# Strip-end merge and output path reworked to a feature-major layout, with the residual and bias added on the tensor engine

A Trainium2 kernel in raw Bass, reviewed for correctness before it was run.

## The reference

~~~python
import numpy as np
import jax
import jax.numpy as jnp
def _softmax(x, axis=-1):
    return jax.nn.softmax(x, axis=axis)
def _gelu(x):
    return jax.nn.gelu(x, approximate=True)
def _silu(x):
    return jax.nn.silu(x)
def _sigmoid(x):
    return jax.nn.sigmoid(x)
def _layernorm(x, axis=-1, eps=1e-5):
    m = jnp.mean(x, axis=axis, keepdims=True)
    v = jnp.var(x, axis=axis, keepdims=True)
    return (x - m) / jnp.sqrt(v + eps)
def _scatter_add(tgt, idx, src, axis=0):
    return tgt.at[idx].add(src)
def _segment_sum(src, seg, n):
    return jax.ops.segment_sum(src, seg, n)
kernel_name = 'mk_adj_preln_d2_adj_64_a04720'
def setup_inputs(seed: int = 0):
    np.random.seed(seed)
    _w = jnp.asarray
    def _rec_inputs():
        import jax
        import jax.numpy as jnp
        _gk = jax.random.key(seed)
        x = -0.000929 + 1 * jax.random.normal(jax.random.fold_in(_gk, 1), (8192, 64), jnp.float32)
        _a = jax.random.bernoulli(jax.random.fold_in(_gk, 2), 0.00195312, (8192, 8192))
        _a = jnp.logical_or(_a, jnp.eye(8192, dtype=bool))
        _af = _a.astype(jnp.float32)
        _af = _af * jax.random.uniform(jax.random.fold_in(_gk, 3), (8192, 8192), jnp.float32, 0.05, 1)
        adj = _af
        return x, adj
    x, adj = _rec_inputs()
    def _L0_gnn_setup():
        import jax, jax.numpy as jnp
        import numpy as np
        N = 16384
        F = 64
        O = 64
        key = jax.random.key(seed)
        k1, k2, k3 = jax.random.split(key, 3)
        features = jax.random.normal(k1, (N, F), dtype=jnp.float32)
        adj = jax.random.uniform(k2, (N, N), dtype=jnp.float32)
        W = jax.random.normal(k3, (O, 2 * F), dtype=jnp.float32)
        return {'features': features, 'adj': adj, 'W': W}
    _L0_gnn_all = _L0_gnn_setup()
    _L0_gnn_in = {k: v for k, v in _L0_gnn_all.items() if k in ('W', )}
    del _L0_gnn_all
    def _L1_gnn_setup():
        import jax, jax.numpy as jnp
        import numpy as np
        N, D_IN, D_OUT = (8192, 64, 64)
        MAX_NEIGH = 100
        DECAY = 0.5
        key = jax.random.key(seed)
        k1, k2, k3, k4 = jax.random.split(key, 4)
        stdv = 1.0 / np.sqrt(D_OUT)
        inputs = {'input': jax.random.normal(k1, (N, D_IN), dtype=jnp.float32), 'adj': jax.random.randint(k2, (N, N), 0, 2).astype(jnp.float32), 'weight': jax.random.uniform(k3, (D_IN, D_OUT), minval=-stdv, maxval=stdv, dtype=jnp.float32), 'bias': jax.random.uniform(k4, (D_OUT,), minval=-stdv, maxval=stdv, dtype=jnp.float32)}
        return inputs
    _L1_gnn_all = _L1_gnn_setup()
    _L1_gnn_in = {k: v for k, v in _L1_gnn_all.items() if k in ('weight', 'bias', )}
    del _L1_gnn_all
    return {
        "x": x,
        "adj": adj,
        "L0_gnn_W": _L0_gnn_in["W"],
        "L1_gnn_weight": _L1_gnn_in["weight"],
        "L1_gnn_bias": _L1_gnn_in["bias"],
    }
def reference(x, adj, L0_gnn_W, L1_gnn_weight, L1_gnn_bias):
    import jax
    import jax.numpy as jnp
    def _L0_gnn_ref(features, adj, W):
        import jax, jax.numpy as jnp
        import numpy as np
        N = 16384
        F = 64
        O = 64
        deg = jnp.sum(adj, axis=1, keepdims=True)
        neigh = adj @ features / (deg + 1.0)
        data = jnp.concatenate([features, neigh], axis=-1)
        return data @ W.T
    def _L1_gnn_ref(input, adj, weight, bias):
        import jax, jax.numpy as jnp
        import numpy as np
        N, D_IN, D_OUT = (8192, 64, 64)
        MAX_NEIGH = 100
        DECAY = 0.5
        support = input @ weight
        mask = (adj != 0).astype(support.dtype)
        rank = jnp.cumsum(mask, axis=1)
        deg = rank[:, -1:]
        k = jnp.minimum(deg, float(MAX_NEIGH))
        pos = rank - (deg - k)
        w = mask * jnp.where(pos > 0, DECAY ** (k - pos), 0.0)
        out = w @ support + bias
        return out
    h = jnp.maximum(_layernorm(x, axis=-1), 0.0)
    x = x + _L0_gnn_ref(h, adj, L0_gnn_W)
    h = jnp.maximum(_layernorm(x, axis=-1), 0.0)
    x = x + _L1_gnn_ref(h, adj, L1_gnn_weight, L1_gnn_bias)
    return x
_drawn_inputs = setup_inputs
def setup_inputs(seed=0):
    import zlib
    import numpy as np
    out = dict(_drawn_inputs(seed))
    spreads = {}
    factors = {'L1_gnn_bias': 4.366}
    for name, (base, spread) in spreads.items():
        noise = np.random.default_rng([zlib.crc32(name.encode()), seed]).standard_normal(out[name].shape)
        drawn = base * np.exp(spread * noise) if base else spread * noise
        out[name] = jnp.asarray(drawn.astype(out[name].dtype))
    for name, factor in factors.items():
        out[name] = (out[name] * factor).astype(out[name].dtype)
    return out
~~~

## The kernel before

This version passed the check below.

Parts that the change does not touch are left out, as marked.

~~~python
from contextlib import ExitStack
import concourse.bass as bass
from concourse import mybir
ALU = mybir.AluOpType
ACT = mybir.ActivationFunctionType
AX_X = mybir.AxisListType.X
RMAX = bass.bass_isa.ReduceOp.max
F32 = mybir.dt.float32
BF16 = mybir.dt.bfloat16
F16 = mybir.dt.float16
U8 = mybir.dt.uint8
I16 = mybir.dt.int16
P = 128
F = 64
CHUNK = 512
STRIP = 2 * CHUNK
TILES = STRIP // P
GROUP = 4
SLOTS = 4
SUMS_AT = 2
MERGE_AT = 3
MAX_NEIGH = 100
EPS = 1e-5
SUPPORT_SCALE = 512.0
LO_SCALE = 2048.0
CODE_UNIT = 128.0
UNSCALE = 2.0 ** (127 - MAX_NEIGH) / SUPPORT_SCALE
PE_SUMS = 2
SQUARES_FROM = 2
DVE_SHARE = 2560
def build_program(nc, x_t, adj_t, w_t, weight, bias, out_t):
# ... lines 32 to 50 left out
    BLOCK_TILES = GROUP * SLOTS
# ... lines 52 to 57 left out
    codes = nc.dram_tensor("codes", (strips * groups, P, GROUP * STRIP), U8, kind="Internal").ap()
    adj_groups = adj_t.rearrange("s g p c -> (s g) p c")
    with ExitStack() as ctx:
        def sb(name, shape, dt):
            return ctx.enter_context(nc.sbuf_tensor(name, shape, dt))
        def psum(name):
            return ctx.enter_context(nc.psum_tensor(name, [P, CHUNK], F32))
        def sem(name):
            return ctx.enter_context(nc.semaphore(name))
# ... lines 67 to 80 left out
        partial_t = sb("partial_t", [P, STRIP], F32)
        t_a = sb("t_a", [P, TILES, F], F32)
        t_b = sb("t_b", [P, TILES, F], F32)
        t_c = sb("t_c", [P, TILES, F], F32)
        st = sb("st", [P, 11, 16], F32)
        ident = sb("ident", [P, P], F32)
        ones = sb("ones", [P, F], F32)
        half_ones = sb("half_ones", [P, 2], F32)
        here = sb("here", [P, P], BF16)
        carry = sb("carry", [P, P], BF16)
        zeros = sb("zeros", [P, CHUNK], BF16)
        w1 = sb("w1", [P, 2, F], F32)
        w2 = sb("w2", [P, 2, F], F32)
        wn = sb("wn", [P, 2, F], F32)
        merge = sb("merge", [P, F], F32)
        bias_bc = sb("bias_bc", [P, F], F32)
        wm = sb("wm", [P, 8], F32)
        pe_sums = w_direct[:].rearrange("p a c -> p (a c)").bitcast(F32)[:, 0:CHUNK]
        rank_ps = [psum("rank_a"), psum("rank_b")]
        l0_ps = psum("l0")
        tr_ps = psum("tr")
        agg_ps = psum("agg")
        sup_ps = psum("sup")
        part_ps = ctx.enter_context(nc.psum_tensor("part", [P, STRIP], F32))
        lin_ps = tr_ps[:]
        deg_ps = sup_ps[:, 0:TILES]
        x_in = [sem(f"x_in{q}") for q in range(len(pieces))]
        par_in = sem("par_in")
# ... lines 109 to 111 left out
        code_in = [sem(f"code_in{g}") for g in range(SLOTS)]
        out_done = [sem(f"out_done{half}") for half in range(2)]
        last_done = sem("last_done")
        sp_waits = sem("sp_waits")
# ... lines 116 to 124 left out
        deg_added = sem("deg_added")
        h_moved = sem("h_moved")
        rank_done = sem("rank_done")
        part_used = sem("part_used")
        relu_done = sem("relu_done")
        l0_done = sem("l0_done")
        neigh_ready = sem("neigh_ready")
        deg_ready = sem("deg_ready")
        ht_ps = sem("ht_ps")
        agg_done = sem("agg_done")
        ht_ready = sem("ht_ready")
        lin_done = sem("lin_done")
        h1_ready = sem("h1_ready")
        h1t_ps = sem("h1t_ps")
        h1t_ready = sem("h1t_ready")
        sup_done = sem("sup_done")
        hi_done = sem("hi_done")
        res_ready = sem("res_ready")
        lo_done = sem("lo_done")
        part_ready = sem("part_ready")
        part_done = sem("part_done")
        var_ready = sem("var_ready")
        std_ready = sem("std_ready")
        own_done = sem("own_done")
        dve_step = sem("dve_step")
        dec_dve = sem("dec_dve")
        dec_act = sem("dec_act")
        l1_done = sem("l1_done")
        o_act = sem("o_act")
        o_dve = sem("o_dve")
        fin_ps = sem("fin_ps")
        y_ready = sem("y_ready")
        feat_o = [neigh_t, deg_part[:, 0:CHUNK]]
        def mask_at(g, k):
            return mask[:, g % 2, k, :]
        LN_STEPS = 9
        def temporaries(count):
            room = support[:].rearrange("p t f -> p (t f)").bitcast(F32)
            return [room[:, q * count * F:(q + 1) * count * F].rearrange("p (t f) -> p t f", f=F) for q in range(2)]
        block = ctx.enter_context(nc.Block())
        @block.sync
        def _(sp):
            def wait(semaphore, count):
                sp.wait_ge(semaphore, count)
                sp.sem_inc(sp_waits, 1)
            for q, (t0, t1) in enumerate(pieces):
                sp.dma_start(x_all[:, t0:t1, :], x_t[:, t0:t1, :]).then_inc(x_in[q], 16)
                if 1 <= q <= SLOTS:
                    sp.dma_start(adj[:, q - 1, :], adj_groups[q - 1]).then_inc(adj_in[q - 1], 16)
            sp.wait_ge(consts, 1)
            for half in range(2):
                rows = slice(half * F, half * F + F)
                sp.dma_start(w1[rows, half, :], w_t[0:F, :]).then_inc(par_in, 16)
                sp.dma_start(w2[rows, half, :], w_t[F:2 * F, :]).then_inc(par_in, 16)
                sp.dma_start(wn[rows, half, :], weight).then_inc(par_in, 16)
            sp.dma_start(bias_bc[:], bias.partition_broadcast(P)).then_inc(par_in, 16)
            def load_block(s, b):
                for g in range(SLOTS):
# ... lines 183 to 192 left out
            with sp.Fori(1, strips) as s:
                load_block(s, 0)
                wait(ht_ps, s)
                sp.dma_start(h_strip[:], h_all[:, bass.ds(s * TILES, TILES), :]).then_inc(hs_in, 16)
                loop(sp, 1, blocks, lambda b: load_block(s, b))
            total = strips * groups
# ... lines 199 to 227 left out
            sp.wait_ge(y_ready, strips)
            sp.dma_start(out_t[:, last * TILES:, :], t_a[:] if last % 2 == 0 else t_c[:]).then_inc(last_done, 16)
            sp.wait_ge(last_done, 16)
        @block.gpsimd
        def _(pool):
            steps = [0]
            def link(ins):
                steps[0] += 1
                ins.then_inc(pool_chain, 1)
                pool.wait_ge(pool_chain, steps[0])
            def diagonal(t, value, base):
                link(nc.gpsimd.affine_select(out=t, in_=t, compare_op=ALU.not_equal, fill=value, base=base,
                                             pattern=[[-1, t.shape[1]]], channel_multiplier=1))
# ... lines 241 to 264 left out
            for half in range(2):
                pool.wait_ge(out_done[half], 16 * ((strips - half) // 2))
        @block.tensor
        def _(pe):
            def rank(s, b, g, k, first, start):
# ... lines 270 to 273 left out
                for c in range(2):
# ... lines 275 to 281 left out
                    nc.tensor.matmul(rank_ps[c][:], here[:], mask_at(g, k)[:, cols], start=start, stop=True,
                                     skip_group_check=True).then_inc(rank_done, 1)
            def l0(s, b, g, k, first, start, opening_sums):
                n = s * groups + b * SLOTS + g
# ... lines 286 to 290 left out
                for c in range(2):
                    cols = slice(k * STRIP + c * CHUNK, k * STRIP + (c + 1) * CHUNK)
                    if opening_sums and g < PE_SUMS:
                        ins = nc.tensor.matmul(agg_ps[F * c:F * c + F, :], ones[:], adj[:, g, cols],
                                               start=g == 0 and k == 0, stop=True, skip_group_check=True)
                        if g == PE_SUMS - 1 and k == GROUP - 1 and c == 1:
                            ins.then_inc(pe_sums_done, 1)
                    ins = nc.tensor.matmul(l0_ps[F * c:F * c + F, :], h_slot[:, g, GROUP - 1 - k, :],
                                           adj[:, g, cols], start=start, stop=True, skip_group_check=True)
                if k == GROUP - 1:
                    ins.then_inc(l0_done, 1)
            def in_half(t):
                return slice((t % 4) * P, (t % 4 + 1) * P)
            def in_pair(t):
                return slice((t // 2) * P, (t // 2 + 1) * P)
            def transposes(nodes):
                for t in range(0, TILES, 2):
                    ins = nc.tensor.matmul(tr_ps[:, in_pair(t)], nodes[:, t:t + 2, :].rearrange("p t f -> p (t f)"), ident[:],
                                           start=True, stop=True)
                return ins
            def pair_products(out, matrix):
                for t in range(0, TILES, 2):
                    ins = nc.tensor.matmul(out[:, t * F:(t + 2) * F], feat_t[:, in_pair(t)],
                                           matrix[:].rearrange("p a f -> p (a f)"), start=True, stop=True)
                return ins
            def end_products(s):
                pe.wait_ge(hs_in, 16 * s)
                ins = transposes(h_strip)
                ins.then_inc(ht_ps, 1)
                pe.wait_ge(neigh_ready, s)
                for t in range(TILES // 2):
                    both = agg_ps[:].rearrange("p (half t f) -> p half t f", half=2, f=F)[:, :, t, :]
                    ins = nc.tensor.matmul(both, neigh_t[:, in_half(t)], w2[:], start=True, stop=True)
                ins.then_inc(agg_done, 1)
            def end_linear(s):
                pe.wait_ge(deg_ready, s)
                if not isinstance(s, int) or s > 1:
                    pe.wait_ge(res_ready, s - 1)
                if isinstance(s, int) and s == 1:
                    pe.wait_ge(pe_sums_ready, 1)
                for t in range(TILES):
                    nc.tensor.matmul(deg_ps[:, t:t + 1], deg_part[:, t * P:(t + 1) * P], ones[:, 0:1],
                                     start=True, stop=True, skip_group_check=True)
                    if isinstance(s, int) and s == 1:
                        nc.tensor.matmul(deg_ps[:, t:t + 1], pe_sums[:, in_half(t)], half_ones[:, t // 4:t // 4 + 1],
                                         start=False, stop=True, skip_group_check=True)
                pe.wait_ge(ht_ready, s)
                ins = pair_products(lin_ps, w1)
                ins.then_inc(lin_done, 1)
            def end_h1t(s):
                pe.wait_ge(h1_ready, s)
                ins = transposes(t_c)
                ins.then_inc(h1t_ps, 1)
            def end_support(s):
                pe.wait_ge(h1t_ready, s)
                ins = pair_products(sup_ps, wn)
                ins.then_inc(sup_done, 1)
            def end_partial(s):
                pe.wait_ge(part_ready, s)
                for t in range(TILES):
                    ins = nc.tensor.matmul(tr_ps[:, t * F:(t + 1) * F], partial_t[:, t * P:(t + 1) * P], merge[:],
                                           start=True, stop=True)
                ins.then_inc(part_done, 1)
            end_at = {(0, 0): [end_products], (0, 2): [end_linear], (2, 1): [end_h1t], (2, 3): [end_support, end_partial]}
            def clear_direct():
                for c in range(2):
                    nc.tensor.matmul(part_ps[:, c * CHUNK:(c + 1) * CHUNK], zeros[:, 0:P], zeros[:],
                                     start=True, stop=True, skip_group_check=True).then_inc(part_used, 1)
            def l1_direct(s, b, g, k, opening):
                step = 2 * (GROUP * (s * groups + b * SLOTS + g) + k)
                parts = support_of(b * -BLOCK_TILES + (tiles - 1 - g * GROUP - k))
                for c in range(2):
                    cols = slice(c * CHUNK, (c + 1) * CHUNK)
                    if opening and c == 0:
                        pe.wait_ge(part_ready, s)
                    pe.wait_ge(relu_done, step + c + 1)
                    ins = nc.tensor.matmul(part_ps[:, cols], parts, w_direct[:, k % 2, cols],
                                           start=opening, stop=True, skip_group_check=True)
                ins.then_inc(part_used, 1)
            def support_of(tile):
                return support[:, bass.ds(tile, 1), :].rearrange("p a f -> p (a f)")
            def sweep_block(s, b, first, start, direct=False, open_direct=False):
                for g in range(SLOTS):
# ... lines 374 to 383 left out
            for s0, s1, direct, _, _ in runs:
                def strip(s):
# ... lines 386 to 388 left out
                    if direct:
                        pe.wait_ge(lo_done, s)
                        sweep_block(s, blocks - direct, False, False, True, True)
                        loop(pe, blocks - direct + 1, blocks, lambda b: sweep_block(s, b, False, False, True))
# ... lines 393 to 395 left out
                if s0 == 0:
                    pe.wait_ge(par_in, 16 * 7)
            o_ps = [[rank_ps[0][:], rank_ps[1][:]], [part_ps[:, 0:CHUNK], part_ps[:, CHUNK:STRIP]]]
            end_late = {0: [end_linear], 7: [end_h1t], 9: [end_support, end_partial]}
            def product_group(s, b, g, stored, before, start):
# ... lines 401 to 405 left out
                for k in reversed(range(GROUP)):
                    tile = b * BLOCK_TILES + (tiles - stored * BLOCK_TILES + g * GROUP + (GROUP - 1 - k))
                    for c in range(2):
                        ins = nc.tensor.matmul(o_ps[s % 2][c], support_of(tile),
                                               w[:, k * STRIP + c * CHUNK:k * STRIP + (c + 1) * CHUNK],
                                               start=start and g == 0 and k == GROUP - 1, stop=True,
                                               skip_group_check=True)
                ins.then_inc(l1_done, 1)
            def product_block(s, b, stored, before, start):
                if start and s == 1:
                    pe.wait_ge(part_ready, strips)
                elif start:
                    pe.wait_ge(o_act, s - 1)
                    pe.wait_ge(o_dve, s - 1)
                for g in range(SLOTS):
                    product_group(s, b, g, stored, before, start)
                    if start and g == MERGE_AT:
                        merge_parts(s)
            def merge_parts(s):
                pe.wait_ge(o_act, s)
                pe.wait_ge(o_dve, s)
                for t in range(TILES):
                    ins = nc.tensor.matmul(agg_ps[:, t * F:(t + 1) * F], feat_o[t // 4][:, (t % 4) * P:(t % 4 + 1) * P],
                                           merge[:], start=True, stop=True)
                ins.then_inc(fin_ps, 1)
            pe.wait_ge(relu_done, 2 * tiles * strips)
            pe.wait_ge(lo_done, strips - 1)
            end_products(strips)
            for m in range(groups):
                if m == groups - TILES // GROUP:
                    pe.wait_ge(lo_done, strips)
                product_group(0, m // SLOTS, m % SLOTS, blocks, 0, m == 0)
                for part in end_late.get(m, []):
                    part(strips)
            for s in range(1, strips):
                product_block(s, 0, stored_in[s], stored_before[s], True)
                loop(pe, 1, stored_in[s], lambda b: product_block(s, b, stored_in[s], stored_before[s], False))
            merge_parts(strips)
        @block.scalar
        def _(act):
            def relu(s, b, g, k):
                n = s * groups + b * SLOTS + g
                step = 2 * (GROUP * n + k)
                for c in range(2):
                    act.wait_ge(rank_done, step + c + 1)
                    nc.scalar.activation(code[:, g, k, c * CHUNK:(c + 1) * CHUNK], rank_ps[c][:], ACT.Relu
                                         ).then_inc(relu_done, 1)
            def relu_direct(s, b, g, k, direct, before):
# ... lines 454 to 456 left out
                for c in range(2):
                    act.wait_ge(rank_done, step + c + 1)
                    nc.scalar.activation(w_direct[:, k % 2, c * CHUNK:(c + 1) * CHUNK].bitcast(I16), rank_ps[c][:],
                                         ACT.Relu, scale=CODE_UNIT).then_inc(relu_done, 1)
            def store_codes(s, b, g):
                n = s * groups + b * SLOTS + g
                act.wait_ge(relu_done, 2 * GROUP * (n + 1))
                act.dma_start(codes[n], code[:, g].rearrange("p k i -> p (k i)")).then_inc(code_out[g], 16)
            def partial_copy(s, before):
                act.wait_ge(part_used, 2 + before * BLOCK_TILES)
                nc.scalar.activation(partial_t[:], part_ps[:], ACT.Copy).then_inc(part_ready, 1)
            def move_h(s, b, g, first, start):
                n = s * groups + b * SLOTS + g
# ... lines 470 to 474 left out
                wrapped = (tiles - GROUP * g) - b * BLOCK_TILES
                nc.scalar.activation(h_slot[:, g % SLOTS], h_wrap[:, bass.ds(wrapped, GROUP), :], ACT.Copy
                                     ).then_inc(h_moved, 1)
            def neigh_copy(s):
                act.wait_ge(l0_done, s * groups)
                nc.scalar.activation(neigh_t[:], l0_ps[:], ACT.Copy).then_inc(neigh_ready, 1)
            def ht_copy(s):
                act.wait_ge(ht_ps, s)
                nc.scalar.activation(feat_t[:], tr_ps[:], ACT.Relu).then_inc(ht_ready, 1)
            def h1t_copy(s):
                act.wait_ge(h1t_ps, s)
                nc.scalar.activation(feat_t[:], tr_ps[:], ACT.Relu).then_inc(h1t_ready, 1)
            def parts_of(s, part):
                return support[:, bass.ds((s - 1) * TILES, TILES), part * F:(part + 1) * F]
            def std(norm, count):
                act.wait_ge(var_ready, norm)
                nc.scalar.activation(st[:, 4, 0:count], st[:, 3, 0:count], ACT.Sqrt).then_inc(std_ready, 1)
            def x1_std(s):
                std(s + len(pieces), TILES)
            def support_hi(s):
                act.wait_ge(sup_done, s)
                nc.scalar.activation(parts_of(s, 0), sup_ps[:].rearrange("p (t f) -> p t f", f=F), ACT.Copy
                                     ).then_inc(hi_done, 1)
            def support_lo(s):
                act.wait_ge(res_ready, s)
                nc.scalar.activation(parts_of(s, 1), t_b[:], ACT.Copy, scale=LO_SCALE).then_inc(lo_done, 1)
            end_at = {(0, 1): ht_copy, (1, 2): x1_std, (2, 2): h1t_copy, (3, 0): support_hi, (3, 2): support_lo}
            def sweep_block(s, b, first, start, before, stored_before):
                if start and not first:
                    neigh_copy(s)
                for g in range(SLOTS):
                    if not (first and start):
                        act.wait_ge(code_out[g], (stored_before + b) * 16)
                    for k in range(GROUP):
                        relu(s, b, g, k)
                        if k == 2:
                            move_h(s, b, g + 1, first, start)
                        if first and isinstance(b, int) and (b * SLOTS + g, k) in squares_at:
                            piece_squares(squares_at[b * SLOTS + g, k])
                        if first and isinstance(b, int) and (b * SLOTS + g, k) in x_std_at:
                            piece_std(x_std_at[b * SLOTS + g, k])
                        if first and start and g * GROUP + k == PE_SUMS * GROUP:
                            act.wait_ge(pe_sums_done, 1)
                            nc.scalar.activation(pe_sums, agg_ps[:], ACT.Copy, scale=1.0 / F).then_inc(pe_sums_ready, 1)
                        if start and not first:
                            if (g, k) == (1, 1):
                                partial_copy(s, before)
# ... lines 522 to 530 left out
            def piece_squares(q):
                count = pieces[q][1] - pieces[q][0]
                centred, squares = temporaries(count)
                act.wait_ge(dve_step, q * LN_STEPS + 1 - (q - SQUARES_FROM) + 3)
                nc.scalar.activation(squares, centred, ACT.Square).then_inc(squares_ready, 1)
            def piece_std(q):
# ... lines 537 to 556 left out
            def sums_out(s, done):
                act.wait_ge(l1_done, done)
                if s > 1:
                    act.wait_ge(fin_ps, s - 1)
                nc.scalar.activation(feat_o[0][:], rank_ps[0][:] if s % 2 else part_ps[:, 0:CHUNK], ACT.Copy
                                     ).then_inc(o_act, 1)
            def decode(b, g, before):
# ... lines 564 to 586 left out
        def _(dve):
            def per_tile(col, count=TILES):
                return st[:, col, 0:count].unsqueeze(2).to_broadcast([P, count, F])
            def centre(src, centred, count, done):
                nc.vector.tensor_reduce(st[:, 0, 0:count], src, AX_X, ALU.add).then_inc(dve_step, 1)
                dve.wait_ge(dve_step, done + 1)
                nc.vector.tensor_scalar(st[:, 1, 0:count], st[:, 0, 0:count], 1.0 / F, None, ALU.mult).then_inc(dve_step, 1)
                dve.wait_ge(dve_step, done + 2)
                nc.vector.tensor_tensor(centred, src, per_tile(1, count), ALU.subtract).then_inc(dve_step, 1)
            def variance(squares, count, done):
                nc.vector.tensor_reduce(st[:, 2, 0:count], squares, AX_X, ALU.add).then_inc(dve_step, 1)
                dve.wait_ge(dve_step, done + 5)
                nc.vector.tensor_scalar(st[:, 3, 0:count], st[:, 2, 0:count], 1.0 / F, EPS, ALU.mult, ALU.add
                                        ).then_inc(var_ready, 1)
            def statistics(src, centred, squares, count, done):
# ... lines 602 to 606 left out
            def root(count, done, norm):
# ... lines 608 to 616 left out
                nc.vector.scalar_tensor_tensor(st[:, 8, 0:count], st[:, 7, 0:count], 1.5, st[:, 5, 0:count],
                                               ALU.add, ALU.mult).then_inc(dve_step, 1)
                dve.wait_ge(dve_step, done + 9)
            def piece_of(q):
                t0, t1 = pieces[q]
                return slice(t0, t1), t1 - t0, temporaries(t1 - t0), q * LN_STEPS + (1 if q > 0 else 0) - max(q - SQUARES_FROM, 0)
            def piece_statistics(q):
                part, count, tmp, done = piece_of(q)
                dve.wait_ge(x_in[q], 16)
                if q < SQUARES_FROM:
                    statistics(x_all[:, part, :], tmp[0], tmp[1], count, done)
                else:
                    centre(x_all[:, part, :], tmp[0], count, done)
            def piece_variance(q):
                part, count, tmp, done = piece_of(q)
# ... lines 632 to 636 left out
                nc.vector.scalar_tensor_tensor(h_all[:, part, :], tmp[0], 0.0, per_tile(8, count), ALU.max, ALU.mult
                                               ).then_inc(h_ready, 1)
                if q == 0:
                    dve.wait_ge(h_ready, 1)
                    nc.vector.tensor_copy(h_wrap[:, 0:GROUP, :], h_all[:, tiles - GROUP:, :]).then_inc(dve_step, 1)
            def scale_weight(done):
                dve.wait_ge(par_in, 16 * 7)
                both = wn[:].rearrange("p a f -> p (a f)")
                nc.vector.tensor_reduce(wm[:, 0:1], both, AX_X, ALU.max).then_inc(dve_step, 1)
                nc.vector.tensor_reduce(wm[:, 1:2], both, AX_X, ALU.min).then_inc(dve_step, 1)
                dve.wait_ge(dve_step, done + 2)
                nc.vector.scalar_tensor_tensor(wm[:, 2:3], wm[:, 1:2], -1.0, wm[:, 0:1], ALU.mult, ALU.max
                                               ).then_inc(wmax_part, 1)
                dve.wait_ge(wmax_all, 1)
                nc.vector.tensor_scalar(wm[:, 4:5], wm[:, 3:4], 1e-30, None, ALU.max).then_inc(dve_step, 1)
                dve.wait_ge(dve_step, done + 3)
                nc.vector.reciprocal(wm[:, 5:6], wm[:, 4:5]).then_inc(dve_step, 1)
                dve.wait_ge(dve_step, done + 4)
                nc.vector.tensor_scalar(both, both, wm[:, 5:6], SUPPORT_SCALE, ALU.mult, ALU.mult).then_inc(dve_step, 1)
                nc.vector.tensor_scalar(merge[:], merge[:], wm[:, 4:5], None, ALU.mult).then_inc(dve_step, 1)
            setup_done = len(pieces) * LN_STEPS + 1 - (len(pieces) - SQUARES_FROM) + 6
            END_STEPS = 6 + LN_STEPS + 1
            def masks(s, b, g, first, start):
                n = s * groups + b * SLOTS + g
                dve.wait_ge(adj_in[g], 16 * (s * blocks + b + 1))
                if not (first and start and g < 2):
                    dve.wait_ge(rank_done, 2 * GROUP * (n - 1) + 2)
                nc.vector.tensor_scalar(mask[:, g % 2].rearrange("p k i -> p (k i)"), adj[:, g, :], 0.0, None,
                                        ALU.not_equal).then_inc(mask_ready, 1)
            def row_sums(s, b, g, first, start):
                n = s * groups + b * SLOTS + g
                if start and g == (PE_SUMS if first else 0):
                    if not first:
                        dve.wait_ge(deg_ready, s)
                    nc.vector.tensor_copy(deg_acc[:], adj[:, g, :]).then_inc(deg_added, 1)
                else:
                    dve.wait_ge(deg_added, n - PE_SUMS)
                    nc.vector.tensor_tensor(deg_acc[:], deg_acc[:], adj[:, g, :], ALU.add).then_inc(deg_added, 1)
            def base(s):
                return setup_done + (s - 1) * END_STEPS
            def fold(s):
                dve.wait_ge(deg_added, s * groups - PE_SUMS)
                half = GROUP * STRIP // 2
                nc.vector.tensor_tensor(deg_acc[:, 0:half], deg_acc[:, 0:half], deg_acc[:, half:], ALU.add
                                        ).then_inc(dve_step, 1)
                dve.wait_ge(dve_step, base(s) + 1)
                nc.vector.tensor_tensor(deg_part[:], deg_acc[:, 0:STRIP], deg_acc[:, STRIP:half], ALU.add
                                        ).then_inc(deg_ready, 1)
            def x1_sum(s):
                own = x_all[:, bass.ds((s - 1) * TILES, TILES), :]
                at = base(s)
                dve.wait_ge(lin_done, s)
                nc.vector.tensor_scalar(st[:, 9, 0:TILES], deg_ps[:, 0:TILES], 1.0, None, ALU.add).then_inc(dve_step, 1)
                dve.wait_ge(dve_step, at + 2)
                nc.vector.reciprocal(st[:, 10, 0:TILES], st[:, 9, 0:TILES]).then_inc(dve_step, 1)
                dve.wait_ge(dve_step, at + 3)
                nc.vector.tensor_tensor(t_a[:], agg_ps[:].rearrange("p (t f) -> p t f", f=F), per_tile(10), ALU.mult
                                        ).then_inc(dve_step, 1)
                dve.wait_ge(dve_step, at + 4)
                nc.vector.tensor_tensor(t_b[:], t_a[:], lin_ps.rearrange("p (t f) -> p t f", f=F), ALU.add
                                        ).then_inc(dve_step, 1)
                dve.wait_ge(dve_step, at + 5)
                nc.vector.tensor_tensor(t_a[:], t_b[:], own, ALU.add).then_inc(dve_step, 1)
            def x1_statistics(s):
                dve.wait_ge(dve_step, base(s) + 6)
                statistics(t_a[:], t_b[:], t_c[:], TILES, base(s) + 6)
            def h1_part(s):
                own = x_all[:, bass.ds((s - 1) * TILES, TILES), :]
                root(TILES, base(s) + 6, s + len(pieces))
                nc.vector.tensor_tensor(t_c[:], t_b[:], per_tile(8), ALU.mult).then_inc(h1_ready, 1)
                nc.vector.tensor_tensor(own, t_a[:], bias_bc[:].unsqueeze(1).to_broadcast([P, TILES, F]), ALU.add
                                        ).then_inc(dve_step, 1)
            def residue(s):
                dve.wait_ge(hi_done, s)
                nc.vector.tensor_tensor(t_b[:], sup_ps[:].rearrange("p (t f) -> p t f", f=F),
                                        support[:, bass.ds((s - 1) * TILES, TILES), 0:F], ALU.subtract
                                        ).then_inc(res_ready, 1)
                dve.wait_ge(part_done, s)
                dve.wait_ge(dve_step, base(s) + END_STEPS)
                own = x_all[:, bass.ds((s - 1) * TILES, TILES), :]
                nc.vector.tensor_tensor(own, own, tr_ps[:].rearrange("p (t f) -> p t f", f=F), ALU.add
                                        ).then_inc(own_done, 1)
            def sweep_block(s, b, first, start):
                end = start and not first
                for g in range(SLOTS):
                    if end and g == 2:
                        x1_sum(s)
                        x1_statistics(s)
                    masks(s, b, g, first, start)
                    if end and g == 0:
                        fold(s)
                    if end and g == 2:
                        h1_part(s)
                    row_sums(s, b, g, first, start)
                    if end and g == 3:
                        residue(s)
            piece_statistics(0)
            piece_h(0)
            masks(0, 0, 0, True, True)
            piece_statistics(1)
            masks(0, 0, 1, True, True)
            piece_h(1)
            piece_statistics(2)
# ... lines 740 to 766 left out
            def sums_out(s, done):
                dve.wait_ge(l1_done, done)
                if s > 1:
                    dve.wait_ge(fin_ps, s - 1)
                nc.vector.tensor_copy(feat_o[1], rank_ps[1][:] if s % 2 else part_ps[:, CHUNK:STRIP]).then_inc(o_dve, 1)
            def result(s):
                dve.wait_ge(fin_ps, s)
                if s > 2:
                    dve.wait_ge(out_done[(s - 1) % 2], (s - 1) // 2 * 16)
                nc.vector.tensor_tensor(t_a[:] if s % 2 else t_c[:], agg_ps[:].rearrange("p (t f) -> p t f", f=F),
                                        x_all[:, bass.ds((s - 1) * TILES, TILES), :], ALU.add).then_inc(y_ready, 1)
            def decode(b, g, before, empty):
                m = (before + b) * SLOTS + g
# ... lines 780 to 786 left out
            for m in range(groups):
                decode(m // SLOTS, m % SLOTS, 0, m < SLOTS)
                if m in end_late:
                    end_late[m](strips)
            dve.wait_ge(own_done, strips)
            for s in range(1, strips):
                before = stored_before[s]
# ... lines 794 to 797 left out
                if stored_in[s] > 1:
                    decode(1, 0, before, False)
                    decode(1, 1, before, False)
                    result(s)
                    decode(1, 2, before, False)
                    decode(1, 3, before, False)
                    loop(dve, 2, stored_in[s], lambda b: [decode(b, g, before, False) for g in range(SLOTS)])
                else:
                    result(s)
            sums_out(strips, stored_total * SLOTS)
            result(strips)
def kernel(x, adj, L0_gnn_W, L1_gnn_weight, L1_gnn_bias):
    import numpy as np
    import concourse.bacc as bacc
    from concourse.bass_utils import run_bass_kernel_spmd
    x, adj = np.asarray(x), np.asarray(adj)
    n = x.shape[0]
    strips, tiles = n // STRIP, n // P
    adj_t = adj.reshape(strips, STRIP, tiles // GROUP, GROUP, P)[:, :, ::-1, ::-1, :]
    arrays = {
        "x_t": np.ascontiguousarray(x.reshape(tiles, P, F).transpose(1, 0, 2)),
        "adj_t": np.ascontiguousarray(adj_t.transpose(0, 2, 4, 3, 1)).reshape(strips, tiles // GROUP, P, GROUP * STRIP),
        "w_t": np.ascontiguousarray(np.asarray(L0_gnn_W).T),
        "weight": np.ascontiguousarray(L1_gnn_weight),
        "bias": np.ascontiguousarray(L1_gnn_bias),
    }
    nc = bacc.Bacc("TRN2", target_bir_lowering=False, num_devices=1)
    args = [nc.dram_tensor(k, a.shape, mybir.dt.from_np(a.dtype), kind="ExternalInput").ap() for k, a in arrays.items()]
    args.append(nc.dram_tensor("out_t", (P, tiles, F), F32, kind="ExternalOutput").ap())
    build_program(nc, *args)
    result = run_bass_kernel_spmd(nc, [arrays], core_ids=[0])
    return np.ascontiguousarray(result.results[0]["out_t"].transpose(1, 0, 2)).reshape(n, F)
~~~

## The change

The partial-sum merge and the final merge now keep `merge` stationary and stream 512 node columns at once, so eight matmuls per merge become two. Results come out feature-major, as `[64*c + f, node]`, and the host undoes that layout. The layer-1 input plus bias is written to `t_b` in a paired tile order and transposed by the PE into `tr_ps`. The partial product is then accumulated on top of it in PSUM, and the vector engine only copies the sum into `x_all`.

~~~diff
--- before.py
+++ after.py
@@ -142,8 +142,9 @@
         res_ready = sem("res_ready")
         lo_done = sem("lo_done")
         part_ready = sem("part_ready")
         part_done = sem("part_done")
+        x1b_ready = sem("x1b_ready")
         var_ready = sem("var_ready")
         std_ready = sem("std_ready")
         own_done = sem("own_done")
         dve_step = sem("dve_step")
@@ -345,12 +346,16 @@
                 pe.wait_ge(h1t_ready, s)
                 ins = pair_products(sup_ps, wn)
                 ins.then_inc(sup_done, 1)
             def end_partial(s):
+                pe.wait_ge(x1b_ready, s)
+                for t in range(TILES // 2):
+                    both = t_b[:, 2 * t:2 * t + 2, :].rearrange("p t f -> p (t f)")
+                    nc.tensor.matmul(tr_ps[:, in_half(t)], both, ident[:], start=True, stop=True, skip_group_check=True)
                 pe.wait_ge(part_ready, s)
-                for t in range(TILES):
-                    ins = nc.tensor.matmul(tr_ps[:, t * F:(t + 1) * F], partial_t[:, t * P:(t + 1) * P], merge[:],
-                                           start=True, stop=True)
+                for c in range(2):
+                    ins = nc.tensor.matmul(tr_ps[F * c:F * c + F, :], merge[:], partial_t[:, c * CHUNK:(c + 1) * CHUNK],
+                                           start=False, stop=True, skip_group_check=True)
                 ins.then_inc(part_done, 1)
             end_at = {(0, 0): [end_products], (0, 2): [end_linear], (2, 1): [end_h1t], (2, 3): [end_support, end_partial]}
             def clear_direct():
                 for c in range(2):
@@ -423,11 +428,10 @@
                         merge_parts(s)
             def merge_parts(s):
                 pe.wait_ge(o_act, s)
                 pe.wait_ge(o_dve, s)
-                for t in range(TILES):
-                    ins = nc.tensor.matmul(agg_ps[:, t * F:(t + 1) * F], feat_o[t // 4][:, (t % 4) * P:(t % 4 + 1) * P],
-                                           merge[:], start=True, stop=True)
+                for c in range(2):
+                    ins = nc.tensor.matmul(agg_ps[F * c:F * c + F, :], merge[:], feat_o[c][:], start=True, stop=True)
                 ins.then_inc(fin_ps, 1)
             pe.wait_ge(relu_done, 2 * tiles * strips)
             pe.wait_ge(lo_done, strips - 1)
             end_products(strips)
@@ -496,9 +500,9 @@
                 nc.scalar.activation(parts_of(s, 0), sup_ps[:].rearrange("p (t f) -> p t f", f=F), ACT.Copy
                                      ).then_inc(hi_done, 1)
             def support_lo(s):
                 act.wait_ge(res_ready, s)
-                nc.scalar.activation(parts_of(s, 1), t_b[:], ACT.Copy, scale=LO_SCALE).then_inc(lo_done, 1)
+                nc.scalar.activation(parts_of(s, 1), t_a[:], ACT.Copy, scale=LO_SCALE).then_inc(lo_done, 1)
             end_at = {(0, 1): ht_copy, (1, 2): x1_std, (2, 2): h1t_copy, (3, 0): support_hi, (3, 2): support_lo}
             def sweep_block(s, b, first, start, before, stored_before):
                 if start and not first:
                     neigh_copy(s)
@@ -654,9 +658,9 @@
                 dve.wait_ge(dve_step, done + 4)
                 nc.vector.tensor_scalar(both, both, wm[:, 5:6], SUPPORT_SCALE, ALU.mult, ALU.mult).then_inc(dve_step, 1)
                 nc.vector.tensor_scalar(merge[:], merge[:], wm[:, 4:5], None, ALU.mult).then_inc(dve_step, 1)
             setup_done = len(pieces) * LN_STEPS + 1 - (len(pieces) - SQUARES_FROM) + 6
-            END_STEPS = 6 + LN_STEPS + 1
+            END_STEPS = 6 + LN_STEPS
             def masks(s, b, g, first, start):
                 n = s * groups + b * SLOTS + g
                 dve.wait_ge(adj_in[g], 16 * (s * blocks + b + 1))
                 if not (first and start and g < 2):
@@ -700,23 +704,24 @@
             def x1_statistics(s):
                 dve.wait_ge(dve_step, base(s) + 6)
                 statistics(t_a[:], t_b[:], t_c[:], TILES, base(s) + 6)
             def h1_part(s):
-                own = x_all[:, bass.ds((s - 1) * TILES, TILES), :]
                 root(TILES, base(s) + 6, s + len(pieces))
                 nc.vector.tensor_tensor(t_c[:], t_b[:], per_tile(8), ALU.mult).then_inc(h1_ready, 1)
-                nc.vector.tensor_tensor(own, t_a[:], bias_bc[:].unsqueeze(1).to_broadcast([P, TILES, F]), ALU.add
-                                        ).then_inc(dve_step, 1)
+                dve.wait_ge(h1_ready, s)
+                nc.vector.tensor_tensor(t_b[:].rearrange("p (t half) f -> p half t f", half=2),
+                                        t_a[:].rearrange("p (half t) f -> p half t f", half=2),
+                                        bias_bc[:].unsqueeze(1).unsqueeze(1).to_broadcast([P, 2, TILES // 2, F]), ALU.add
+                                        ).then_inc(x1b_ready, 1)
             def residue(s):
                 dve.wait_ge(hi_done, s)
-                nc.vector.tensor_tensor(t_b[:], sup_ps[:].rearrange("p (t f) -> p t f", f=F),
+                dve.wait_ge(x1b_ready, s)
+                nc.vector.tensor_tensor(t_a[:], sup_ps[:].rearrange("p (t f) -> p t f", f=F),
                                         support[:, bass.ds((s - 1) * TILES, TILES), 0:F], ALU.subtract
                                         ).then_inc(res_ready, 1)
                 dve.wait_ge(part_done, s)
-                dve.wait_ge(dve_step, base(s) + END_STEPS)
-                own = x_all[:, bass.ds((s - 1) * TILES, TILES), :]
-                nc.vector.tensor_tensor(own, own, tr_ps[:].rearrange("p (t f) -> p t f", f=F), ALU.add
-                                        ).then_inc(own_done, 1)
+                nc.vector.tensor_copy(x_all[:, bass.ds((s - 1) * TILES, TILES), :].rearrange("p t f -> p (t f)"), tr_ps[:]
+                                      ).then_inc(own_done, 1)
             def sweep_block(s, b, first, start):
                 end = start and not first
                 for g in range(SLOTS):
                     if end and g == 2:
@@ -825,5 +830,6 @@
     args = [nc.dram_tensor(k, a.shape, mybir.dt.from_np(a.dtype), kind="ExternalInput").ap() for k, a in arrays.items()]
     args.append(nc.dram_tensor("out_t", (P, tiles, F), F32, kind="ExternalOutput").ap())
     build_program(nc, *args)
     result = run_bass_kernel_spmd(nc, [arrays], core_ids=[0])
-    return np.ascontiguousarray(result.results[0]["out_t"].transpose(1, 0, 2)).reshape(n, F)
+    out = result.results[0]["out_t"].reshape(2, F, strips, CHUNK).transpose(2, 0, 3, 1)
+    return np.ascontiguousarray(out).reshape(n, F)
~~~

## The check

The check is the build for the chip, then a run in the instruction-level simulator with its race detector on. The run must end, and the outputs must be finite and agree with the reference within bounds. The ways it can end:

A. it passes
B. a data race: two accesses to the same memory (SBUF, PSUM or DRAM) that nothing orders, a PSUM bank conflict among them
C. a semaphore race: a wait that different increments can meet, or an increment or clear that is not ordered with a wait and can change what the wait sees
D. deadlock or hang: instructions wait on each other for ever, whether the build finds the cycle, the simulator stops, or the run times out
E. NaN or inf turns up in an output or on the way
F. wrong values: finite, but they differ from the reference by more than the check allows
G. a read of memory that was never written or still holds another tile's data, or an access out of bounds
H. the build refuses the kernel: no space, an operand or instruction that the hardware rules do not allow, or a check of the builder such as low-precision accumulation
I. the chip stops the program with an error

## The review, before the run

**PSUM accumulation in `end_partial` (least trusted).** `tr_ps` is `[P, CHUNK]` F32, exactly one 2 KiB bank. Four transposes go into it at columns 0:128, 128:256, 256:384 and 384:512, each with `start=True`. Then two matmuls per strip add `merge` times `partial_t` with `start=False` over all 512 columns.

The Trainium skill, "PSUM — Partial Sum Buffer", says a start matmul clears the written-bits, though not the data, of the whole bank in every quadrant it touches. It also says a later non-start matmul overwrites wherever the bit is clear.

Each transpose writes 128 partitions, so it clears all four quadrants:
- t=0 sets the bits of 0:128.
- t=1 clears the bank and sets 128:256.
- t=2 leaves only 256:384 set.
- t=3 leaves only 384:512 set.

The `start=False` matmuls therefore add in columns 384:512 and replace the data in columns 0:384. In each 512-node chunk, 384 nodes lose `x + L0 + bias` and keep only the partial product. That is 768 of every 1024 nodes, in all eight strips. The missing term is of order one, and every value stays finite.

The old use of four start transposes per bank was harmless because nothing accumulated on them. The degree code interleaves each column's start matmul with its own `start=False` partner, so it also survives the clear. `start=t == 0` on the transposes would be consistent here. `skip_group_check=True` silences the group check on this pattern. The merge pair itself is fine across c, since partitions 0:64 and 64:128 are different quadrants.

**Layout.** `t_b[p, 2t+half] = t_a[p, 4*half+t] + bias`, so a pair transposes to `tr_ps[64*half+f, 128*t+p]`. This matches node `512*half + 128*t + p` and `partial_t[:, c*CHUNK:...]`. `merge_parts` gives the same layout in `agg_ps`. The host reshape `(2, F, strips, CHUNK)` and `transpose(2, 0, 3, 1)` restores node order. Safe.

**`tr_ps` ordering.** `end_support` waits `h1t_ready`, so ACT's read in `h1t_copy` is over before the new transposes. DVE reads only after `part_done`, which the last merge matmul raises. Safe.

**`t_b`.** DVE waits `h1_ready` before overwriting the operand of the `t_c` product. PE reads after `x1b_ready`. The next DVE write is in `x1_sum(s+1)`, after `residue(s)` has waited `part_done`. Safe.

**`t_a`.** `residue` waits `x1b_ready` before overwriting it, and ACT reads it after `res_ready`. The next write in `x1_sum(s+1)` follows `lin_done`. That requires `ht_ready(s+1)`, which ACT raises after `support_lo(s)` in its queue. In the last phase `result(1)` writes `t_a` after `fin_ps`, which PE raises after `pe.wait_ge(lo_done, strips)`. Safe.

**`x_all`.** `x1_sum` has read `own` by step base+6, which DVE waits for, before `residue` replaces it. `result` runs after `dve.wait_ge(own_done, strips)`. Safe.

**Counts.** The bias add no longer increments `dve_step`. Per strip there are 6 steps plus 9 from the layernorm, so `END_STEPS = 15` agrees with `root` waiting `done + 9`. `x1b_ready`, `part_done` and `own_done` each rise once per strip. Safe.

**Deadlock.** PE waits `x1b_ready`, raised in `h1_part` before DVE blocks in `residue` on `hi_done` and `part_done`. `hi_done` needs `sup_done`, which PE raises before `end_partial`. No cycle.

**Operands.** Matmuls are at most 512 columns with M=64 at partitions 0 or 64, as `l0` already does. The bias add has three free dimensions. FP32 identity transposes were already in use.

The remaining doubt is whether the simulator clears bits per bank, as the chip does, or only per written element.

A 0.13, B 0.03, C 0.01, D 0.02, E 0.01, F 0.77, G 0.01, H 0.02, I 0.00

Forecast: F

## The result

The version gave wrong values.

~~~text
output 0 (8192, 64): relative error 8.652e-01 (under 2e-2 is asked for); farthest at (2650, 11): 0.07449115067720413 for -31.37645721435547
~~~

## The repair

A later version passed the same check. Against the failing version:

~~~diff
--- before.py
+++ after.py
@@ -341,26 +341,26 @@
             def end_h1t(s):
                 pe.wait_ge(h1_ready, s)
                 ins = transposes(t_c)
                 ins.then_inc(h1t_ps, 1)
             def end_support(s):
                 pe.wait_ge(h1t_ready, s)
                 ins = pair_products(sup_ps, wn)
                 ins.then_inc(sup_done, 1)
             def end_partial(s):
+                pe.wait_ge(part_ready, s)
+                for c in range(2):
+                    nc.tensor.matmul(tr_ps[F * c:F * c + F, :], merge[:], partial_t[:, c * CHUNK:(c + 1) * CHUNK],
+                                     start=True, stop=True, skip_group_check=True)
                 pe.wait_ge(x1b_ready, s)
                 for t in range(TILES // 2):
                     both = t_b[:, 2 * t:2 * t + 2, :].rearrange("p t f -> p (t f)")
-                    nc.tensor.matmul(tr_ps[:, in_half(t)], both, ident[:], start=True, stop=True, skip_group_check=True)
-                pe.wait_ge(part_ready, s)
-                for c in range(2):
-                    ins = nc.tensor.matmul(tr_ps[F * c:F * c + F, :], merge[:], partial_t[:, c * CHUNK:(c + 1) * CHUNK],
-                                           start=False, stop=True, skip_group_check=True)
+                    ins = nc.tensor.matmul(tr_ps[:, in_half(t)], both, ident[:], start=False, stop=True, skip_group_check=True)
                 ins.then_inc(part_done, 1)
             end_at = {(0, 0): [end_products], (0, 2): [end_linear], (2, 1): [end_h1t], (2, 3): [end_support, end_partial]}
             def clear_direct():
                 for c in range(2):
                     nc.tensor.matmul(part_ps[:, c * CHUNK:(c + 1) * CHUNK], zeros[:, 0:P], zeros[:],
                                      start=True, stop=True, skip_group_check=True).then_inc(part_used, 1)
             def l1_direct(s, b, g, k, opening):
                 step = 2 * (GROUP * (s * groups + b * SLOTS + g) + k)
                 parts = support_of(b * -BLOCK_TILES + (tiles - 1 - g * GROUP - k))
~~~

## Which parts matter

Each of these was run through the same check:

- only the part of the repair at lines 350 to 350 (from `pe.wait_ge(x1b_ready, s)`) of the failing version: gave wrong values, as before
- only the part of the repair at lines 353 to 357 (from `nc.tensor.matmul(tr_ps[:, in_half(t)], both, ident[:], start=True, sto`) of the failing version: gave wrong values ("output 0 (8192, 64): relative error 8.024e-02 (under 2e-2 is asked for); farthest at (5103, 44): -33.48246765136719 for -28.897403717041016")

## Why

The fault is in the new `end_partial`. It writes four identity products into the single bank `tr_ps`, each as `nc.tensor.matmul(tr_ps[:, in_half(t)], both, ident[:], start=True, stop=True, skip_group_check=True)`. It then expects two merge matmuls with `start=False` to add over all 512 columns.

A start matmul clears the written-bits of its whole 2 KiB bank in the quadrants it touches, and leaves the data outside its own output alone. Each product covers 128 partitions, hence all four quadrants. After t=0 only the bits of columns 0:128 are set, and each later product clears the previous ones. After t=3 only 384:512 remain set.

The merge matmuls therefore add in 384:512 and overwrite 0:384. `residue` copies the bank into `x_all`, so three nodes in four lose the layer-1 input plus bias and keep only the layer-1 sums.

The message fits. Node 2650 is offset 602 in its strip, which is half 1, column 90, inside 0:384. A value near zero, 0.0745, stands against −31.38. If the relative error is a ratio of norms (its formula is not shown), losing nearly everything on three quarters of the nodes gives about √0.75 = 0.866. The message says 8.652e-01.

The repair turns the order round. The two merge matmuls come first with `start=True`. Each covers all 512 columns on its own pair of quadrants, so every bit of the bank is set. The four identity products follow with `start=False` and add everywhere. This is a cure: the sums are right, and no check is loosened, since `skip_group_check=True` was already there. The wait on `part_ready` moves along with the merge matmuls that read `partial_t`. Nothing suggests that its place mattered by itself.

The partial runs show that neither half is enough.

With only the inserted merge matmuls, the old products still follow with `start=True` and the old `start=False` merges come last. The bits are in the same state as before and the values are as wrong as before.

With only the second half, the merge matmuls are gone and the products use `start=False` with nothing to open the bank. The last earlier writer of `tr_ps` is `end_h1t`, whose four `start=True` transposes of `t_c` leave only 384:512 set. The new products overwrite 0:384 and add to stale normalised values in 384:512. The layer-1 partial is missing everywhere as well.

The reported worst element agrees. Node 5103 is offset 1007 in its strip, which is half 1, column 495. There the stale entry belongs to the same node and feature, because tile 7 is the odd member of the last pair in both layouts. The difference, −33.48 against −28.90, is −4.59, a plausible layernorm value for so large an entry. How the 8.024e-02 divides between stale data and missing partial is not settled.

The rest of the change stays in the passing version: the feature-major layout, the host reshape, `END_STEPS`, the swap of `t_a` and `t_b`, and `merge_parts`. None of it is part of the fault. A smaller edit, `start=t == 0` on the products with the original order kept, should also work by the same rule; not run.

The fault in the failing run does not test the clearing quadrant by quadrant, since every identity product covers all four. The repaired order relies on it: the second merge matmul, with `start=True` on partitions 64:128, must leave the bits of partitions 0:64 set.

## On a chip

Yes. The Trainium skill, "PSUM — Partial Sum Buffer", reports as measured on trn2 that a start matmul clears the bits of the whole bank in its quadrants, and that such a mistake gives wrong numbers with no error. No run on a chip is shown.

## The review in hindsight

The review named the cause and the letter. The deciding step was to list the bits after each product, "t=3 leaves only 384:512 set", and then apply the `start=False` matmuls to that state. This gave the exact split, 768 of every 1024 nodes wrong, which the error of 8.652e-01 fits if it is a ratio of norms.

One statement was too weak: "The missing term is of order one". The term includes `data @ W.T` with 128 standard-normal weights per output, so it is typically several units, and the worst element missed by about 31. That did not change the forecast.

The doubt it kept, whether the simulator clears per bank or per element, is settled by the result: with clearing per element the columns 0:384 would have come out right. Its alternative, `start=t == 0`, was not run.

## What to carry to other kernels

When a matmul that only overwrote its target becomes the base of an accumulation, write out which columns of the bank still have their bits set after every start matmul. Several starts on different columns of the same bank and quadrants are harmless while nothing adds to them, but an add issued after all of them overwrites every column except the last start's. Check that each quadrant of the bank is opened by one start per accumulation, issued before everything that adds, and that no later start falls in that quadrant before the sum is complete. Simply removing the starts is no cure, because the bits and data of the bank's previous user then decide what is added.
